# A change to a kernel

A Trainium2 kernel in Tile. Each change is traced through the code before it is run; then its result is given, and at the end why.

## The inputs

From the reference program:

~~~python
kernel_name = 'mk_recurrent_d1_jaxref_r2_9a3359'
_drawn_inputs = setup_inputs
def setup_inputs(seed: int=0):
    np.random.seed(seed)
    _w = jnp.asarray
    def _L0_attn_setup():
        import jax, jax.numpy as jnp
        import numpy as np
        D_MODEL = 512
        N_HEADS = 16
        D_K = D_MODEL // N_HEADS
        WINDOW = 256
        NEG_INF = -1e+30
        key = jax.random.key(seed)
        ks = jax.random.split(key, 9)
        d = D_MODEL
        scale = 0.02
        return {'x': jax.random.normal(ks[0], (1, 1024, d), dtype=jnp.float32), 'Wq': jax.random.normal(ks[1], (d, d), dtype=jnp.float32) * scale, 'bq': jax.random.normal(ks[2], (d,), dtype=jnp.float32) * scale, 'Wk': jax.random.normal(ks[3], (d, d), dtype=jnp.float32) * scale, 'bk': jax.random.normal(ks[4], (d,), dtype=jnp.float32) * scale, 'Wv': jax.random.normal(ks[5], (d, d), dtype=jnp.float32) * scale, 'bv': jax.random.normal(ks[6], (d,), dtype=jnp.float32) * scale, 'Wo': jax.random.normal(ks[7], (d, d), dtype=jnp.float32) * scale, 'bo': jax.random.normal(ks[8], (d,), dtype=jnp.float32) * scale}
    _L0_attn_in = _L0_attn_setup()
    def _L0_ffn_setup():
        import jax, jax.numpy as jnp
        import numpy as np
        MAX_VAL = 100.0
        key = jax.random.key(seed)
        k1, k2, k3 = jax.random.split(key, 3)
        B, S, D_IN, D_OUT = (4, 4096, 512, 512)
        x = jax.random.normal(k1, (B, S, D_IN), dtype=jnp.float32)
        weights = jax.random.normal(k2, (D_OUT, D_IN), dtype=jnp.float32)
        scale = jnp.ones((D_OUT,), dtype=jnp.float32)
        bias = jax.random.normal(k3, (D_OUT,), dtype=jnp.float32)
        return {'x': x, 'weights': weights, 'scale': scale, 'bias': bias}
    _L0_ffn_in = _L0_ffn_setup()
    _d = {'L0_attn_x': _L0_attn_in['x'], 'L0_attn_Wq': _L0_attn_in['Wq'], 'L0_attn_bq': _L0_attn_in['bq'], 'L0_attn_Wk': _L0_attn_in['Wk'], 'L0_attn_bk': _L0_attn_in['bk'], 'L0_attn_Wv': _L0_attn_in['Wv'], 'L0_attn_bv': _L0_attn_in['bv'], 'L0_attn_Wo': _L0_attn_in['Wo'], 'L0_attn_bo': _L0_attn_in['bo'], 'L0_ffn_weights': _L0_ffn_in['weights'], 'L0_ffn_scale': _L0_ffn_in['scale'], 'L0_ffn_bias': _L0_ffn_in['bias']}
    _x0 = _d['L0_attn_x']
    _d['L0_attn_x'] = jax.random.normal(jax.random.fold_in(jax.random.key(seed), 1), (8, 1024, 512), dtype=_x0.dtype)
    del _x0
    return _d
def setup_inputs(seed=0):
    import zlib
    import numpy as np
    out = dict(_drawn_inputs(seed))
    spreads = {'L0_ffn_scale': (1.0, 0.2)}
    factors = {'L0_attn_bq': 22.212, 'L0_attn_bk': 64.0, 'L0_ffn_bias': 3.253}
    for name, (base, spread) in spreads.items():
        noise = np.random.default_rng([zlib.crc32(name.encode()), seed]).standard_normal(out[name].shape)
        drawn = base * np.exp(spread * noise) if base else spread * noise
        out[name] = jnp.asarray(drawn.astype(out[name].dtype))
    for name, factor in factors.items():
        out[name] = (out[name] * factor).astype(out[name].dtype)
    return out
~~~

## The kernel

This version passes the check below.

~~~python
import math
from contextlib import ExitStack
import concourse.bass as bass
import concourse.tile as tile
from concourse import mybir
from concourse.masks import make_identity
from concourse._compat import with_exitstack
F32 = mybir.dt.float32
F32R = mybir.dt.float32r
BF16 = mybir.dt.bfloat16
AF = mybir.ActivationFunctionType
ALU = mybir.AluOpType
AX = mybir.AxisListType
P = 128
B = 8
L = 1024
D = 512
H = 16
DK = D // H
WINDOW = 256
NT = L // P
NC = D // P
NH = P // DK
HALF = 512
EPS = 1e-5
MAX_VAL = 100.0
MASKED = -1e30
LOWEST = -3.0e38
SCALE = 1.0 / math.sqrt(DK)
NW = L // WINDOW
MT = P // NW
assert MT == 32 and DK == 32 and NW == 4
S_QUADS = [
    [(4, 0, 512)],
    [(5, 0, 512)],
    [(6, 0, 512)],
    [(7, 0, 512)],
    [(7, 512, 1024)],
    [(4, 512, 640), (6, 512, 896)],
    [(5, 512, 768), (1, 0, 256)],
    [(3, 0, 512)],
    [(0, 0, 128), (2, 0, 384)],
]
T_QUADS = [
    [(1, 0, 0)],
    [(1, 1, 0)],
    [(1, 2, 0)],
    [(1, 3, 0)],
    [(1, 4, 0)],
    [(1, 5, 128), (1, 7, 384)],
    [(1, 6, 256), (0, 2, 256)],
    [(0, 0, 0)],
    [(0, 1, 128), (0, 3, 384)],
]
NQ = len(T_QUADS)
assert NQ == len(S_QUADS)
FIRST = {1: 0, 0: 6}
LAST = {1: 6, 0: 8}
TOTAL = {1: 0, 0: 7}
@with_exitstack
def tile_gated_window_attention(
    ctx: ExitStack,
    tc: tile.TileContext,
    x: bass.AP,
    wq: bass.AP,
    bq: bass.AP,
    wk: bass.AP,
    bk: bass.AP,
    wv: bass.AP,
    bv: bass.AP,
    wo: bass.AP,
    bo: bass.AP,
    fw: bass.AP,
    fscale: bass.AP,
    fbias: bass.AP,
    out: bass.AP,
):
    nc = tc.nc
    PSUM = bass.MemoryType.PSUM
    def pool(name, bufs, **kw):
        return ctx.enter_context(tc.tile_pool(name=name, bufs=bufs, **kw))
    const = pool("const", 1)
    xpool = pool("xpool", 5)
    xres = pool("xres", 3)
    seq = pool("seq", 2)
    vpool = pool("vpool", 12)
    qk = pool("qk", 3)
    heads = pool("heads", 6)
    probs = pool("probs", 2)
    total = pool("total", 1)
    tmp = pool("tmp", 5)
    parts = pool("parts", 1)
    rows_p = pool("rows", 1)
    small = pool("small", 4)
    spill = pool("spill", 2, space=bass.MemoryType.DRAM)
    ps_q = pool("ps_q", 1, space=PSUM)
    ps_a = pool("ps_a", 2, space=PSUM)
    ps_t = pool("ps_t", 2, space=PSUM)
    ctx.enter_context(tc.manual_schedule())
    def head_rows(h):
        return slice(h * DK, (h + 1) * DK)
    def bank(name, dtype=F32, n=512):
        return ps_t.tile([P, n], dtype, tag="bank", name=name)
    def temp(name):
        return tmp.tile([P, D], F32, tag="tmp", name=name)
    def tokens(a, b, it):
        return a[b].rearrange("(w m) d -> m w d", w=NW)[it * MT : (it + 1) * MT]
    xt = {}
    def load_x(b, it, queue=nc.sync):
        where, tag = (vpool, "v") if (b, it // 4) == (0, 1) else (xpool, "x")
        t = where.tile([P, D], F32, tag=tag, name=f"x_{b}_{it}")
        queue.dma_start(t, tokens(x, b, it))
        xt[b, it] = t
    staged = {}
    def fetch_weight(name, src, tiles, queues):
        staged[name] = [t[:, o, :] for t in tiles for o in range(t.shape[1])]
        n = D // len(tiles)
        for i, t in enumerate(tiles):
            queues[i % len(queues)].dma_start(t, src[i * n : (i + 1) * n, :].rearrange("(o p) d -> p o d", p=P))
    def chunks(where, tag, name):
        t = where.tile([P, NC, D], F32, tag=tag, name=name)
        return [t[:, 0:2, :], t[:, 2:4, :]]
    for it in range(4):
        load_x(0, it, (nc.sync, nc.scalar)[it % 2])
        if it == 1:
            fetch_weight("wk", wk, chunks(probs, "p", "wk_st"), [nc.sync, nc.scalar])
    bias_r = temp("bias_r")[0 : 3 * NC, 0:P]
    for i, src in enumerate((bq, bk, bv)):
        nc.sync.dma_start(bias_r[i * NC : (i + 1) * NC, :], src.rearrange("(c p) -> c p", p=P))
    bias_c = const.tile([P, 3 * NC], F32, name="bias_c")
    bq_c, bk_c, bv_c = (bias_c[:, i * NC : (i + 1) * NC] for i in range(3))
    for it in range(4, NT):
        load_x(0, it)
    fetch_weight("wq", wq, chunks(probs, "p", "wq_st"), [nc.sync])
    fetch_weight("wv", wv, chunks(total, "total1", "wv_st"), [nc.sync])
    fetch_weight("fw", fw, chunks(total, "total0", "fw_st"), [nc.sync])
    rows = {}
    for name, src in (("fscale", fscale), ("fbias", fbias), ("bo", bo)):
        t = const.tile([P, D], F32, name=f"{name}_r")
        nc.sync.dma_start(t, src.partition_broadcast(P))
        rows[name] = t
    fetch_weight(
        "wo", wo,
        [heads.tile([P, 1, D], F32, tag="a0", name=f"wo_st_{o}") for o in range(NC)], [nc.sync],
    )
    ident = const.tile([P, P], F32, name="ident")
    make_identity(nc, ident)
    identb = const.tile([P, P], BF16, name="identb")
    neg_half = const.tile([P, 4], F32, name="neg_half")
    nc.gpsimd.memset(neg_half, -0.5)
    ones = const.tile([P, DK], F32, name="ones")
    nc.gpsimd.memset(ones, 1.0)
    neg1 = const.tile([P, P], BF16, name="neg1")
    nc.gpsimd.memset(neg1, -1.0)
    after = const.tile([P, P], BF16, name="after")
    place_of = const.tile([P, P], BF16, name="place_of")
    stage = temp("stage")[:, 0:P]
    nc.gpsimd.memset(after, 0.0)
    nc.gpsimd.memset(stage, 0.0)
    for h in range(NH):
        own = after[h * MT : (h + 1) * MT, :].rearrange("r (m w) -> r m w", w=NW)
        nc.gpsimd.affine_select(
            out=own, in_=own, compare_op=ALU.is_ge, fill=MASKED, base=0,
            pattern=[[-1, MT], [0, NW]], channel_multiplier=1,
        )
    def more_constants():
        nc.vector.tensor_copy(identb, ident)
        for h in range(NH):
            own = slice(h * MT, (h + 1) * MT)
            nc.vector.tensor_copy(
                stage[own, :].rearrange("r (m w) -> r m w", w=NW),
                ident[own, own].unsqueeze(2).to_broadcast([MT, MT, NW]),
            )
        nc.vector.tensor_copy(place_of, stage)
    class Work:
        def __init__(
            self, cost, run, split=None, edge=False, late=False, ready=None, turn=False,
            opens=False, closes=False, slow=False,
        ):
            self.cost, self.run, self.split = cost, run, split
            self.edge, self.late, self.turn = edge or turn, late, turn
            self.opens, self.closes, self.slow = opens, closes, closes and slow
            self.ready = ready or (lambda: True)
            self.early = False
    wT, turned = {}, set()
    copies = [0]
    def evacuate(dst, src):
        copies[0] += 1
        if copies[0] % 2:
            nc.vector.tensor_copy(dst, src)
        else:
            nc.scalar.copy(dst, src)
    def turn_weight(name):
        def turn(c):
            if c == 0:
                wT[name] = const.tile(
                    [P, NC, D], F32R if name == "fw" else F32, name=f"{name}T"
                )
            dst = wT[name]
            if name == "wk":
                if c == 0:
                    staged["quad"] = ps_q.tile([P, NH, 512], F32, tag="quad", name="wkT")
                ps = staged["quad"][:, c, :]
            else:
                ps = bank(f"{name}T_{c}")
            for o in range(NC):
                nc.tensor.transpose(
                    ps[:, o * P : (o + 1) * P], staged[name][o][:, c * P : (c + 1) * P], ident
                )
            if name == "fw":
                sg = temp(f"sign_{c}")
                nc.vector.tensor_scalar(sg, ps, 0.0, 2.0, ALU.is_ge, ALU.mult)
                nc.vector.tensor_scalar(dst[:, c, :], sg, -1.0, None, ALU.add)
            elif name == "wo":
                nc.scalar.mul(dst[:, c, :], ps, 0.5)
                turned.add(("wo", c))
            elif name == "wk":
                staged["copy", c] = lambda: (
                    nc.vector.tensor_copy(dst[:, c, :], ps) if c % 2
                    else nc.scalar.copy(dst[:, c, :], ps)
                )
            else:
                evacuate(dst[:, c, :], ps)
        return [lambda c=c: turn(c) for c in range(NC)]
    xnT, scaled, normed = {}, set(), set()
    def norm_work(b, half):
        its = range(4 * half, 4 * half + 4)
        mv, rstd, shift_by = {}, {}, {}
        def stats(i, it):
            if i == 0:
                mv[0] = small.tile([P, 4, 2], F32, tag="mv", name=f"mv_{b}_{half}")
            st = small.tile([P, 6], F32, tag="st", name=f"st_{b}_{it}")
            nc.vector.bn_stats(st, xt[b, it])
            nc.vector.bn_aggr(mv[0][:, i, :], st)
        def scale(lo=0, hi=4):
            if lo == 0:
                rstd[0] = small.tile([P, 4], F32, tag="rstd", name=f"rstd_{b}_{half}")
            r = rstd[0][:, lo:hi]
            nc.gpsimd.tensor_scalar(r, mv[0][:, lo:hi, 1], EPS, None, ALU.add)
            nc.gpsimd.tensor_tensor(r, r, neg_half[:, lo:hi], ALU.pow)
            if b == 0:
                return
            shift_by[0] = small.tile([P, 4], F32, tag="nmr", name=f"nmr_{b}_{half}")
            scaled.add((b, half))
            nc.gpsimd.tensor_tensor(shift_by[0], mv[0][:, :, 0], rstd[0], ALU.mult)
            nc.gpsimd.tensor_scalar(shift_by[0], shift_by[0], -1.0, None, ALU.mult)
        def normalise(i, it):
            x = xt[b, it]
            normed.add((b, it))
            if b == 0:
                nc.vector.tensor_scalar(
                    x, x, mv[0][:, i, 0:1], rstd[0][:, i : i + 1], ALU.subtract, ALU.mult
                )
                return
            nc.scalar.activation(
                x, x, AF.Identity, bias=shift_by[0][:, i : i + 1], scale=rstd[0][:, i : i + 1]
            )
        def turn(i, it):
            if (b, half) not in xnT:
                xnT[b, half] = seq.tile([P, NC, HALF], F32, tag="xnT", name=f"xnT_{b}_{half}")
            turned.add((b, it))
            ps = bank(f"xnT_ps_{b}_{it}")
            x = xt.pop((b, it))
            normed.discard((b, it))
            for c in range(NC):
                nc.tensor.transpose(ps[:, c * P : (c + 1) * P], x[:, c * P : (c + 1) * P], ident)
            nc.scalar.copy(
                xnT[b, half][:, :, i * P : (i + 1) * P], ps.rearrange("p (c t) -> p c t", c=NC)
            )
        return (
            [lambda i=i, it=it: stats(i, it) for i, it in enumerate(its)],
            scale,
            [lambda i=i, it=it: normalise(i, it) for i, it in enumerate(its)],
            [lambda i=i, it=it: turn(i, it) for i, it in enumerate(its)],
        )
    def xn_cols(b, it):
        return xnT[b, it // 4][:, :, (it % 4) * P : (it % 4 + 1) * P]
    vt, qt, kt, gd = {}, {}, {}, {}
    def product(name, pairs, cost, after, ready=None, slow=False):
        hold = []
        n = len(pairs)
        def chunk(i, lo=0, hi=512):
            if i == 0 and lo == 0:
                hold.append(bank(name))
            lhsT, rhs = pairs[i]()
            for q in range(NH):
                cols = head_rows(q)
                nc.tensor.matmul(
                    hold[0][cols, lo:hi], lhsT=lhsT[:, cols], rhs=rhs[:, lo:hi],
                    start=(i == 0 and lo == 0), stop=(i == n - 1), skip_group_check=True,
                )
            if i == n - 1 and hi == 512:
                after(hold[0])
        def work(i):
            def piece(lo, hi, split=None):
                return Work(
                    (hi - lo) / 512 * cost, lambda: chunk(i, lo, hi), split, ready=ready,
                    opens=i == 0 and lo == 0, closes=i == n - 1 and hi == 512, slow=slow,
                )
            def split(part):
                at = min(max(64 * math.ceil(part / cost * 8 - 0.3), 192), 320)
                return [piece(0, at), piece(at, 512)]
            return piece(0, 512, split)
        return [work(i) for i in range(n)]
    def values_work(b, it):
        def after(ps):
            vt[b, it] = vpool.tile([P, D], F32, tag="v", name=f"v_{b}_{it}")
            nc.scalar.copy(vt[b, it], ps)
        return product(
            f"v_ps_{b}_{it}",
            [(lambda c=c: (xn_cols(b, it)[:, c, :], wT["wv"][:, c, :])) for c in range(NC)],
            0.86,
            after,
            lambda: (b, it) in turned,
        )
    def heads_work(b, g, half, which):
        w, bias, into = {"q": ("wq", bq_c, qt), "k": ("wk", bk_c, kt)}[which]
        def after(ps):
            if (b, g) not in into:
                into[b, g] = qk.tile([P, L], F32, tag=which, name=f"{which}_{b}_{g}")
            nc.scalar.activation(
                into[b, g][:, half * HALF : (half + 1) * HALF], ps, AF.Identity,
                bias=bias[:, g : g + 1], scale=1.0,
            )
        return product(
            f"{which}_ps_{b}_{g}_{half}",
            [
                (lambda c=c: (wT[w][:, c, g * P : (g + 1) * P], xnT[b, half][:, c, :]))
                for c in range(NC)
            ],
            0.86,
            after,
            lambda: all((b, half * 4 + i) in turned for i in range(4)),
        )
    def gate_work(b, it, plain=False):
        part, y, t = {}, {}, {}
        def split():
            src = xn_cols(b, it)
            for i in range(2):
                part[i] = parts.tile([P, NC, P], F32R, tag=f"x{i}", name=f"x{i}_{b}_{it}", bufs=2)
            nc.scalar.copy(part[0], src)
            nc.gpsimd.tensor_tensor(part[1], src, part[0].bitcast(F32), ALU.subtract)
        def after(ps):
            y[0] = temp(f"y_{b}_{it}")
            nc.vector.tensor_tensor(ps, ps, rows["fscale"], ALU.mult)
            nc.vector.tensor_tensor(y[0], ps, rows["fbias"], ALU.add)
            nc.gpsimd.tensor_scalar(y[0], y[0], MAX_VAL, -MAX_VAL, ALU.min, ALU.max)
        def squash():
            t[0] = temp(f"t_{b}_{it}")
            nc.scalar.activation(t[0], y[0], AF.Tanh, scale=0.5)
        def finish():
            nc.vector.scalar_tensor_tensor(t[0], t[0], 1.0, y[0], ALU.add, ALU.mult)
            if b not in gd:
                gd[b] = spill.tile([NT, P, D], F32, tag="g", name=f"g_{b}")
            nc.sync.dma_start(gd[b][it], t[0])
        squash = Work(0, squash, ready=lambda: 0 in y)
        finish = Work(0, finish, ready=lambda: 0 in t)
        hold = []
        def passes(i):
            if i == 0:
                hold.append(bank(f"y_ps_{b}_{it}"))
            for c in range(NC):
                nc.tensor.matmul(
                    hold[0], lhsT=part[i][:, c, :], rhs=wT["fw"][:, c, :],
                    start=(i == 0 and c == 0), stop=(i == 1 and c == NC - 1),
                )
            if i:
                after(hold[0])
        def both():
            passes(0)
            passes(1)
        if plain:
            main = product(
                f"y_ps_{b}_{it}",
                [(lambda c=c: (xn_cols(b, it)[:, c, :], wT["fw"].bitcast(F32)[:, c, :]))
                 for c in range(NC)],
                0.86,
                after,
                slow=True,
            )
            return None, main, squash, finish
        halves = [
            Work(1.0, lambda: passes(0), edge=True, ready=lambda: bool(part), opens=True),
            Work(1.0, lambda: passes(1), ready=lambda: bool(hold), closes=True, slow=True),
        ]
        main = Work(
            2.0, both, lambda _: halves, edge=True, ready=lambda: bool(part),
            opens=True, closes=True, slow=True,
        )
        split = Work(0, split, ready=lambda: (b, it) in turned)
        return split, [main], squash, finish
    mt = const.tile([P, NT, P], BF16, name="mt")
    nc.gpsimd.memset(mt, 0.0)
    pm = const.tile([P, 2, NT, NH], F32, name="pm")
    nc.gpsimd.memset(pm, LOWEST)
    shift = {}
    def quad(name):
        return ps_q.tile([P, NH, 512], F32, tag="quad", name=name)
    def maxima_quad(b, g, n):
        sc = quad(f"s_{b}_{g}_{n}")
        at, masked = 0, []
        for i, lo, hi in S_QUADS[n]:
            at += hi - lo
            if lo <= i * P < hi:
                masked.append(at // P - 1)
        if masked:
            step = max(masked[-1] - masked[0], 1)
            for h in range(NH):
                rows_h = after[head_rows(h), :].unsqueeze(1)
                nc.tensor.matmul(
                    sc[:, h, :].rearrange("p (a t) -> p a t", t=P)[:, masked[0] :: step, :],
                    lhsT=place_of[head_rows(h), :],
                    rhs=rows_h.to_broadcast([MT, len(masked), P]),
                    start=True,
                    stop=False,
                    skip_group_check=True,
                )
        at = 0
        for i, lo, hi in S_QUADS[n]:
            w = hi - lo
            for h in range(NH):
                nc.tensor.matmul(
                    sc[:, h, at : at + w],
                    lhsT=qt[b, g][head_rows(h), i * P : (i + 1) * P],
                    rhs=kt[b, g][head_rows(h), lo:hi],
                    start=(at == 0 and not masked),
                    stop=True,
                    skip_group_check=True,
                )
            at += w
        at = 0
        for i, lo, hi in S_QUADS[n]:
            w = hi - lo
            nc.vector.tensor_reduce(
                pm[:, 0 if lo == 0 else 1, i, :], sc[:, :, at : at + w], AX.X, ALU.max
            )
            at += w
    def shift_parts(half):
        its = slice(half * 4, half * 4 + 4)
        m = small.tile([P, 4, NH, 4], F32, tag="m", name="m", bufs=2)
        part = mt.rearrange("p i (h r) -> p i h r", h=NH)[:, its]
        both = pm.rearrange("p c i h -> p i h c")[:, its]
        def reduce(out, of, op=ALU.add, **kw):
            with nc.allow_low_precision(reason="parts of a maximum, together exact"):
                nc.vector.tensor_reduce(out, of, AX.X, op, **kw)
        reduce(m[:, :, :, 0], both, ALU.max)
        reduce(part[:, :, :, 0], both, ALU.max)
        reduce(m[:, :, :, 1], part[:, :, :, 0:1], negate=True)
        reduce(m[:, :, :, 2], m[:, :, :, 0:2])
        reduce(part[:, :, :, 1], m[:, :, :, 0:2])
        reduce(m[:, :, :, 3], part[:, :, :, 1:2], negate=True)
        reduce(part[:, :, :, 2], m[:, :, :, 2:4])
    def shift_rows(b, g, half):
        ps = bank(f"mT_ps_{b}_{g}_{half}")
        for i in range(4):
            for h in range(NH):
                nc.tensor.matmul(
                    ps[head_rows(h), i * P : (i + 1) * P],
                    lhsT=mt[:, half * 4 + i, head_rows(h)], rhs=identb,
                    start=(i == 0), stop=True, skip_group_check=True,
                )
        t = rows_p.tile([P, HALF], BF16, tag=f"shift{half}", name=f"shift_{b}_{g}_{half}")
        nc.scalar.copy(t, ps)
        shift[b, g, half] = t
    def segments(n):
        at, segs = 0, []
        for f, j, lo in T_QUADS[n]:
            segs.append((f, j, lo, HALF - lo, at))
            at += HALF - lo
        return segs, at
    pts = {}
    def probs_quad(b, g, n):
        segs, width = segments(n)
        sc = quad(f"t_{b}_{g}_{n}")
        for k, (f, j, lo, w, at) in enumerate(segs):
            for h in range(NH):
                r = slice(h * DK, h * DK + 3)
                nc.tensor.matmul(
                    sc[:, h, at : at + w],
                    lhsT=neg1[r, :],
                    rhs=shift[b, g, f][r, lo : lo + w],
                    start=(k == 0),
                    stop=False,
                    skip_group_check=True,
                )
        for f, j, lo, w, at in segs:
            if j * P >= f * HALF:
                for h in range(NH):
                    nc.tensor.matmul(
                        sc[:, h, at : at + P],
                        lhsT=after[head_rows(h), :],
                        rhs=place_of[head_rows(h), :],
                        start=False,
                        stop=False,
                        skip_group_check=True,
                    )
        for f, j, lo, w, at in segs:
            q0 = f * HALF + lo
            for h in range(NH):
                nc.tensor.matmul(
                    sc[:, h, at : at + w],
                    lhsT=kt[b, g][head_rows(h), j * P : (j + 1) * P],
                    rhs=qt[b, g][head_rows(h), q0 : q0 + w],
                    start=False,
                    stop=True,
                    skip_group_check=True,
                )
        into = [f for f in (0, 1) if TOTAL[f] == n]
        if into:
            pt = total.tile([P, NH, HALF], F32, tag=f"total{into[0]}", name=f"p_{b}_{g}_{n}")
        else:
            pt = probs.tile([P, NH, HALF], F32, tag="p", name=f"p_{b}_{g}_{n}")
        nc.scalar.activation(pt[:, :, :width], sc[:, :, :width], AF.Exp, scale=SCALE)
        pts[b, g, n] = pt
    av = {}
    aT = {}
    def attend_quad(b, g, n):
        segs, _ = segments(n)
        for k, (f, j, lo, w, at) in enumerate(segs):
            first = n == FIRST[f]
            if first:
                av[b, g, f] = ps_a.tile([P, HALF], F32, tag="av", name=f"av_{b}_{g}_{f}")
            for h in range(NH):
                nc.tensor.matmul(
                    av[b, g, f][head_rows(h), lo : lo + w],
                    lhsT=vt[b, j][:, g * P + h * DK : g * P + (h + 1) * DK],
                    rhs=pts[b, g, n][:, h, at : at + w],
                    start=first,
                    stop=(n == LAST[f] and all(s[0] != f for s in segs[k + 1 :])),
                    skip_group_check=True,
                )
    def add_probs(b, g, n, held=False):
        def add(f, m, lo, w, at):
            t, p = pts[b, g, TOTAL[f]], pts[b, g, m]
            n_at_once = max(HALF // w, 1)
            for h in range(0, NH, n_at_once):
                hs = slice(h, h + n_at_once)
                nc.gpsimd.tensor_tensor(
                    t[:, hs, lo : lo + w], t[:, hs, lo : lo + w], p[:, hs, at : at + w], ALU.add
                )
        for f, j, lo, w, at in segments(n)[0]:
            if n > TOTAL[f] and not held:
                add(f, n, lo, w, at)
        for f in (0, 1):
            if n == TOTAL[f] and held:
                for early in range(FIRST[f], n):
                    for f2, j, lo, w, at in segments(early)[0]:
                        if f2 == f:
                            add(f, early, lo, w, at)
    def keep_sum(b, g, f, ps):
        aT[b, g, f] = heads.tile([P, HALF], F32, tag=f"a{f}", name=f"aT_{b}_{g}_{f}")
        nc.scalar.copy(aT[b, g, f], ps)
    def sum_keys(b, g, f):
        ps = bank(f"sum_{b}_{g}_{f}")
        for h in range(NH):
            nc.tensor.matmul(
                ps[head_rows(h), :],
                lhsT=ones,
                rhs=pts[b, g, TOTAL[f]][:, h, :],
                start=True,
                stop=True,
                skip_group_check=True,
            )
        keep_sum(b, g, f, ps)
    sums = {}
    def sum_quad(b, g, n):
        segs, _ = segments(n)
        for k, (f, j, lo, w, at) in enumerate(segs):
            first = n == FIRST[f]
            last = n == LAST[f] and all(s[0] != f for s in segs[k + 1 :])
            if first:
                sums[f] = bank(f"sum_{b}_{g}_{f}")
            for h in range(NH):
                nc.tensor.matmul(
                    sums[f][head_rows(h), lo : lo + w],
                    lhsT=ones,
                    rhs=pts[b, g, n][:, h, at : at + w],
                    start=first,
                    stop=last,
                    skip_group_check=True,
                )
            if last:
                keep_sum(b, g, f, sums[f])
    def invert(b, g, f, part):
        r = aT[b, g, f][:, part * P : (part + 1) * P]
        nc.vector.reciprocal(r, r)
    def normalise_heads(b, g, f, part=None):
        cols = slice(0, HALF) if part is None else slice(part * P, (part + 1) * P)
        nc.vector.tensor_tensor(
            aT[b, g, f][:, cols], av[b, g, f][:, cols], aT[b, g, f][:, cols], ALU.mult
        )
    back = {}
    def output_work(b, it):
        def fetch():
            g = xres.tile([P, D], F32, tag="io", name=f"gb_{b}_{it}")
            nc.sync.dma_start(g, gd[b][it])
            where, tag = (xres, "io") if b + 1 < B else (xpool, "x")
            xr = where.tile([P, D], F32, tag=tag, name=f"xb_{b}_{it}")
            nc.sync.dma_start(xr, tokens(x, b, it))
            back[it] = g, xr
        def after(ps):
            gb, xr = back.pop(it)
            s = temp(f"s_{b}_{it}")
            nc.vector.tensor_tensor(ps, ps, rows["bo"], ALU.add)
            nc.vector.tensor_tensor(s, ps, gb, ALU.mult)
            nc.gpsimd.tensor_tensor(s, s, xr, ALU.add)
            nc.sync.dma_start(tokens(out, b, it), s)
        pairs = [
            (lambda g=g: (aT[b, g, it // 4][:, (it % 4) * P : (it % 4 + 1) * P], wT["wo"][:, g, :]))
            for g in range(NC)
        ]
        return fetch, product(f"o_ps_{b}_{it}", pairs, 0.86, after, lambda: it in back, True)
    def last_output(b, it):
        gb, xr = back.pop(it)
        s = temp(f"s_{b}_{it}")
        def ahead():
            nc.gpsimd.tensor_tensor(s, gb, rows["bo"], ALU.mult)
            nc.gpsimd.tensor_tensor(xr, xr, s, ALU.add)
        def rest():
            for part, queue in enumerate((nc.sync, nc.scalar)):
                at = slice(part * 256, part * 256 + 256)
                ps = bank(f"o_ps_{b}_{it}_{part}")
                for g in range(NC):
                    for h in range(NH):
                        cols = slice((it % 4) * P + h * DK, (it % 4) * P + (h + 1) * DK)
                        nc.tensor.matmul(
                            ps[head_rows(h), 0:256],
                            lhsT=aT[b, g, it // 4][:, cols],
                            rhs=wT["wo"][:, g, at],
                            start=(g == 0),
                            stop=(g == NC - 1),
                            skip_group_check=True,
                        )
                nc.vector.tensor_tensor(s[:, at], ps[:, 0:256], gb[:, at], ALU.mult)
                nc.vector.tensor_tensor(s[:, at], s[:, at], xr[:, at], ALU.add)
                queue.dma_start(tokens(out, b, it)[:, :, at], s[:, at])
        return ahead, rest
    def row_work():
        wide = []
        def spread():
            wide.append(temp("bvb").rearrange("p (c t) -> p c t", c=NC))
            nc.vector.tensor_copy(wide[0], bv_c.unsqueeze(2).to_broadcast([P, NC, P]))
        def after(ps):
            nc.vector.scalar_tensor_tensor(rows["bo"], rows["bo"], 0.5, ps, ALU.mult, ALU.add)
        return spread, product(
            "bo_ps", [(lambda c=c: (wide[0][:, c, :], wT["wo"][:, c, :])) for c in range(NC)], 0.86, after,
            lambda: bool(wide) and all(("wo", c) in turned for c in range(NC)), True,
        )
    STEADY = (
        "V4 G2 V5 q20 | V7 G3 V6 k20 q21 G4 k21",
        "O4 G5 O5 | q30 N0 k30 O6 q31 G6 k31 G7",
        "N1 O7 O0 | O1 k00' V0' q00' O2 O3 q01'",
        "k01' V1' | q11' G0' V2' k10' G1' V3' k11' q10'",
    )
    OPENING = (
        "V2 G0 V3 V4 G1 V5 V7 V6 G2 k20 q21 k21",
        "G3 q20 q30 N0 k30 | G4 q31 G5 k31 G6 V0'",
        "G7 N1 W0 V1' W1 | k00' W2 q00' W3 V2' V3' q01'",
        "k01' G0' | q11' k10' R G1' k11' q10'",
    )
    CLOSING = (
        "V4 V5 | q20 V7 V6 k20 q21 k21",
        "O4 O5 | q30 k30 O6 q31 O7 k31",
        "H2 O0 H3 O1 H4 O2 H5 O3 H6 H7 |",
        "-",
    )
    class Block:
        def __init__(self, at, main):
            self.at, self.main, self.head, self.tail = at, main, [], []
            self.early = False
        def work(self):
            def free(fns):
                return [fn if isinstance(fn, Work) else Work(0, fn) for fn in fns]
            works = free(self.head) + self.main + free(self.tail)
            for w in works:
                w.early = self.early
            return works
    blocks, links = [], []
    def link(i, fn, tail=False):
        links.append((i, fn, tail))
    def plan(b, g, text):
        for word in text.split():
            kind, number = word[0], word.strip("'")[1:]
            bb = b + word.count("'")
            i = len(blocks)
            if kind == "|":
                for block in blocks:
                    block.early = block.early or block.at == (b, g)
                continue
            if kind == "N":
                half = int(number)
                stats, scale, normalise, turn = norm_work(b + 1, half)
                for k in range(4):
                    done = lambda key=(b + 1, 4 * half + k): key in normed
                    there = lambda key=(b + 1, 4 * half + k): key in xt
                    link(
                        i - 5 + (2 + k // 2 if half else 0) + k // 2,
                        Work(0, stats[k], late=True, ready=there),
                    )
                    by = lambda key=(b + 1, half): key in scaled
                    link(i + half + max(1, k), Work(0, normalise[k], ready=by))
                    link(i + half + 2 + k, Work(0.5, turn[k], turn=True, ready=done))
                link(i - 2 + 2 * half, Work(0, scale, late=True, ready=there))
                continue
            if kind == "-":
                main = []
            elif kind in "qk":
                main = heads_work(bb, int(number[0]), int(number[1]), kind)
            elif kind == "V":
                main = values_work(bb, int(number))
            elif kind == "W":
                main = [Work(0.5, turn_weight("wo")[int(number)], turn=True)]
            elif kind == "R":
                spread, main = row_work()
                link(i - 3, spread)
            elif kind == "O":
                fetch, main = output_work(b - 1, int(number))
                link(i - 1, fetch)
            else:
                split, main, squash, finish = gate_work(bb, int(number), kind == "H")
                if split is not None:
                    link(i - 3, split)
                later = 1 if b in (0, B - 1) else 0
                link(i + 2 + later, squash)
                link(i + 3 + later, finish)
            blocks.append(Block((b, g), main))
    for b in range(B):
        for g in range(NC):
            n0 = len(blocks)
            plan(b, g, (OPENING if b == 0 else STEADY if b + 1 < B else CLOSING)[g])
            if b + 1 == B:
                continue
            if g == 0:
                for it in range(4):
                    link(n0 + 1 + it, lambda b=b, it=it: load_x(b + 1, it))
            elif g == 1:
                for k in range(4):
                    ready = lambda key=(b + 1, k - 1): key[1] < 0 or key in turned
                    fn = lambda b=b, it=4 + k: load_x(b + 1, it)
                    link(n0 + 5 + k, Work(0, fn, ready=ready), True)
    for i, fn, tail in links:
        block = blocks[min(max(i, 0), len(blocks) - 1)]
        if isinstance(fn, Work) and fn.cost:
            block.main.insert(len(block.main) - 1, fn)
        elif tail or i >= len(blocks):
            block.tail.append(fn)
        else:
            block.head.append(fn)
    def beside(b, g):
        return [work for block in blocks if block.at == (b, g) for work in block.work()]
    class Beside:
        def __init__(self, work, own):
            self.work = list(work)
            self.own = list(own)
        def share(self):
            even = (sum(w.cost for w in self.work) + sum(self.own)) / len(self.own)
            return even - self.own.pop(0)
        def closes_slowly(self, want):
            for w in self.work:
                want -= w.cost
                if w.slow or want < 0:
                    return w.slow and want > -0.1
            return False
        def turn_ahead(self):
            i = next((i for i, w in enumerate(self.work) if w.turn), None)
            if i is None or not self.work[i].ready():
                return 0
            cost = 0.0
            for w in self.work:
                cost += 0 if w.turn else w.cost
                if cost > 2.4:
                    return 0
                if w.cost and not w.ready():
                    w = self.work.pop(i)
                    w.run()
                    return w.cost
            return 0
        def fill(self, want, kept=None, early=False, turns=1):
            spent, edge, put_off = 0.0, [], []
            since, slow, next_open = 9.0, False, False
            while self.work:
                w = self.work[0]
                if early and not w.early:
                    break
                free = w.cost == 0
                if not (free or w.turn or w.ready()):
                    while edge:
                        edge.pop(0).run()
                if not w.ready() or w.turn and turns < 1:
                    if not (free or w.turn):
                        break
                    turns = 0 if w.turn else turns
                    put_off.append(self.work.pop(0))
                    continue
                if w.late:
                    behind.append(w)
                elif free and kept is not None:
                    kept.append(w)
                elif free or spent + w.cost <= want + 0.1:
                    if w.edge:
                        edge.append(w)
                    else:
                        w.run()
                elif spent > want - (0.3 if w.cost == 1 else 0.1):
                    break
                elif w.split:
                    self.work[0:1] = w.split(want - spent)
                    for part in self.work[:2]:
                        part.early = w.early
                    continue
                elif w.edge:
                    edge.append(w)
                else:
                    w.run()
                if w.opens:
                    next_open = since < 9
                since += w.cost
                if w.closes:
                    since, slow, next_open = 0.0, w.slow, False
                turns -= w.turn
                spent += w.cost
                self.work.pop(0)
            again = []
            for w in edge:
                if w.turn and next_open and (slow or since < 0.8):
                    again.append(w)
                else:
                    w.run()
            self.work[0:0] = again + put_off
            if again:
                spent -= sum(w.cost for w in again)
                spent += self.fill(want - spent, kept, early, 0)
            return spent
    behind = []
    sides = {}
    def side(b, g):
        if (b, g) not in sides:
            old = (b, g) != (0, 0)
            own = [0.35, 0, 0.86 * old, 0, 0, 0, 0, 0.35, 0.86]
            sides[b, g] = Beside(beside(b, g), own)
        return sides[b, g]
    norms = [norm_work(0, half) for half in range(2)]
    warm = ps_a.tile([P, 512], F32, tag="av", name="warm")
    def idle_turns(n):
        for _ in range(n):
            nc.tensor.transpose(warm[:, 0:P], ident, ident)
    idle_turns(36)
    stats, scale, normalise, turn = norms[0]
    key_turns, first_keys = turn_weight("wk"), heads_work(0, 0, 0, "k")
    first_keys = [w.split(0.43) for w in first_keys]
    stats[0]()
    stats[1]()
    scale(0, 2)
    for k in range(2):
        normalise[k]()
    for k in range(2):
        turn[k]()
    idle_turns(4)
    for c in range(NC):
        key_turns[c]()
    staged["copy", 0]()
    stats[2]()
    staged["copy", 2]()
    staged["copy", 1]()
    staged["copy", 3]()
    stats[3]()
    scale(2, 4)
    for k in range(2, 4):
        normalise[k]()
    for low, _ in first_keys:
        low.run()
    ps = ps_a.tile([P, 512], F32, tag="av", name="bias_ps")
    nc.tensor.transpose(ps[:, 0 : 3 * NC], bias_r, ident[0 : 3 * NC, 0 : 3 * NC])
    nc.scalar.copy(bias_c, ps[:, 0 : 3 * NC])
    idle_turns(6)
    for k in range(2, 4):
        turn[k]()
        idle_turns(4)
    for _, high in first_keys:
        high.run()
    more_constants()
    stats, scale = norms[1][:2]
    for k in range(0, 4, 2):
        stats[k]()
        stats[k + 1]()
        scale(k, k + 2)
    for fn in turn_weight("wq"):
        fn()
    for w in heads_work(0, 0, 0, "q"):
        w.run()
    for k in range(4):
        norms[1][2][k]()
        norms[1][3][k]()
    for w in heads_work(0, 0, 1, "q"):
        w.run()
    def woven(works, turns):
        turns = [Work(0.5, fn) for fn in turns]
        return works[:2] + turns[:1] + works[2:] + turns[1:]
    wv_turns, fw_turns = turn_weight("wv"), turn_weight("fw")
    start = heads_work(0, 0, 1, "k")
    start += woven(heads_work(0, 1, 1, "q"), wv_turns[:2])
    start += woven(heads_work(0, 1, 0, "k"), wv_turns[2:])
    start += values_work(0, 0)
    start += woven(heads_work(0, 1, 1, "k"), fw_turns[:2])
    start += woven(heads_work(0, 1, 0, "q"), fw_turns[2:])
    start += values_work(0, 1)
    start = Beside(start, [0] * NQ)
    for n in range(NQ):
        maxima_quad(0, 0, n)
        if n == 6:
            shift_parts(1)
        if n == NQ - 1:
            shift_parts(0)
        start.fill(start.share())
        if n == 7:
            shift_rows(0, 0, 1)
    start.fill(1e9)
    steps = [(b, g, n) for b in range(B) for g in range(NC) for n in range(NQ)]
    for s, (b, g, n) in enumerate(steps):
        last = (b, g) == (B - 1, NC - 1)
        nxt = None if last else (b, g + 1) if g + 1 < NC else (b + 1, 0)
        old = None if (b, g) == (0, 0) else (b, g - 1) if g else (b - 1, NC - 1)
        turn = {0: (b, g, 0), 7: (*nxt, 1) if nxt else None}.get(n)
        add = {LAST[1] + 2: None if last else (b, g, 1), 2: (*old, 0) if old else None}.get(n)
        now, kept = side(b, g), []
        mine = now.own[0]
        share = now.share()
        line = [now, side(*nxt)] if nxt else [now]
        def fill(want, kept=None, turns=1):
            spent = 0.0
            for one in line:
                if spent < want - 0.1:
                    spent += one.fill(want - spent, kept, one is not now, turns)
                if any(w.cost and not w.turn for w in one.work):
                    break
            return spent
        probs_quad(b, g, n)
        if s:
            attend_quad(*steps[s - 1])
            if last and n:
                sum_quad(*steps[s - 1])
            else:
                add_probs(*steps[s - 1], held=True)
        if add:
            sum_keys(*add)
            invert(*add, 0)
        if n == 0 and old is not None:
            invert(*old, 1, 2)
            invert(*old, 1, 3)
        first = nxt is not None and turn and now.closes_slowly(1.2 - mine)
        if first:
            shift_rows(*turn)
        want = max(1.2 + 0.86 * (s == 0) - mine, 0.0) if nxt else share
        spent = fill(want, kept, 0)
        if nxt and spent < want - 0.5:
            spent += fill(want - spent, kept)
        share -= spent
        if turn and not first:
            shift_rows(*turn)
        if nxt is not None:
            maxima_quad(*nxt, n)
            if n == 6:
                shift_parts(1)
            if n == 8:
                shift_parts(0)
        if not last:
            add_probs(b, g, n)
        if add:
            invert(*add, 1)
        if old is not None:
            if n == 0:
                normalise_heads(*old, 1)
            if n == 3:
                invert(*old, 0, 2)
                invert(*old, 0, 3)
            if n == 4:
                normalise_heads(*old, 0)
        if last and n == LAST[1] + 1:
            for part in range(4):
                invert(b, g, 1, part)
            normalise_heads(b, g, 1)
        for w in kept:
            w.run()
        spent = now.fill(1e9) if n == NQ - 1 else 0.0
        if nxt:
            want = max(share, 2.45 if len(S_QUADS[n]) > 1 else 2.35) - spent
            turned_now = now.turn_ahead()
            want -= turned_now
            want -= fill(want, turns=0 if turned_now else 1)
            if want > 0.5:
                want -= fill(want, turns=2)
        if n == NQ - 1:
            if nxt:
                for w in now.work:
                    w.early = True
                side(*nxt).work[0:0] = now.work
            continue
        for w in behind[:2]:
            w.run()
        del behind[:2]
    b, g = B - 1, NC - 1
    attend_quad(b, g, NQ - 1)
    sum_quad(b, g, NQ - 1)
    units = {it: output_work(b, it) for it in range(NT)}
    order = (4, 5, 6, 7, 0, 1, 2, 3)
    for it in order[:2]:
        units[it][0]()
    for i, it in enumerate(order):
        if i + 2 < NT:
            units[order[i + 2]][0]()
        if i + 1 < NT and order[i + 1] < 4:
            invert(b, g, 0, order[i + 1])
            normalise_heads(b, g, 0, order[i + 1])
        if it == order[-1]:
            rest()
            continue
        if it == order[-2]:
            ahead, rest = last_output(b, order[-1])
            ahead()
        for w in units[it][1]:
            w.run()
_INS = [
    "L0_attn_x",
    "L0_attn_Wq",
    "L0_attn_bq",
    "L0_attn_Wk",
    "L0_attn_bk",
    "L0_attn_Wv",
    "L0_attn_bv",
    "L0_attn_Wo",
    "L0_attn_bo",
    "L0_ffn_weights",
    "L0_ffn_scale",
    "L0_ffn_bias",
]
_OUTS = [((B, L, D), "float32")]
def kernel(**inputs):
    import numpy as _np
    import concourse.bacc as _bacc
    import concourse.tile as _tile
    from concourse import mybir as _mybir
    from concourse.bass_utils import run_bass_kernel_spmd as _run
    nc = _bacc.Bacc("TRN2", target_bir_lowering=False, num_devices=1)
    arrays, args = {}, []
    for name in _INS:
        a = _np.ascontiguousarray(inputs[name])
        arrays[f"in_{name}_dram"] = a
        args.append(
            nc.dram_tensor(
                f"in_{name}_dram", a.shape, _mybir.dt.from_np(a.dtype), kind="ExternalInput"
            ).ap()
        )
    for i, (shape, dtype) in enumerate(_OUTS):
        dt = _mybir.dt.from_np(_np.dtype(dtype))
        args.append(nc.dram_tensor(f"out_{i}_dram", shape, dt, kind="ExternalOutput").ap())
    with _tile.TileContext(nc) as tc:
        tile_gated_window_attention(tc, *args)
    r = _run(nc, [arrays], core_ids=[0])
    got = tuple(r.results[0][f"out_{i}_dram"] for i in range(len(_OUTS)))
    return got[0]
~~~

## The check

Each version is built for the chip and then run in the instruction-level simulator with its race detector on. The run must end, and the outputs must be finite and agree with the reference within bounds. A version can fail by a data race, a semaphore race, a deadlock, NaN or inf, wrong values, a read of memory that it has not written, or a refusal by the build. The simulator fills memory that was never written with NaN and refuses most reads of bytes that still belong to an earlier tile. Tile gives a tile its slot at its first write; tiles of one tag take their slots in the order in which the code first writes them, while other ready work may be reordered; a deadlock over slots is found when the kernel is built.

## Change 1, to the kernel above

~~~diff
--- before.py
+++ after.py
@@ -631,8 +631,8 @@
                             stop=(g == NC - 1),
                             skip_group_check=True,
                         )
-                nc.vector.tensor_tensor(s[:, at], ps[:, 0:256], gb[:, at], ALU.mult)
-                nc.vector.tensor_tensor(s[:, at], s[:, at], xr[:, at], ALU.add)
+                nc.vector.tensor_tensor(ps[:, 0:256], ps[:, 0:256], gb[:, at], ALU.mult)
+                nc.vector.tensor_tensor(s[:, at], ps[:, 0:256], xr[:, at], ALU.add)
                 queue.dma_start(tokens(out, b, it)[:, :, at], s[:, at])
         return ahead, rest
     def row_work():
@@ -658,10 +658,11 @@
         "G7 N1 W0 V1' W1 | k00' W2 q00' W3 V2' V3' q01'",
         "k01' G0' | q11' k10' R G1' k11' q10'",
     )
+    BEFORE_LAST = STEADY[:3] + ("k01' V1' | q11' G0' V2' k10' V3' k11' q10'",)
     CLOSING = (
         "V4 V5 | q20 V7 V6 k20 q21 k21",
         "O4 O5 | q30 k30 O6 q31 O7 k31",
-        "H2 O0 H3 O1 H4 O2 H5 O3 H6 H7 |",
+        "H2 H1 O0 H3 O1 H4 O2 H5 O3 H6 H7 |",
         "-",
     )
     class Block:
@@ -724,10 +725,11 @@
                 link(i + 2 + later, squash)
                 link(i + 3 + later, finish)
             blocks.append(Block((b, g), main))
+    PLANS = [OPENING] + [STEADY] * (B - 3) + [BEFORE_LAST, CLOSING]
     for b in range(B):
         for g in range(NC):
             n0 = len(blocks)
-            plan(b, g, (OPENING if b == 0 else STEADY if b + 1 < B else CLOSING)[g])
+            plan(b, g, PLANS[b][g])
             if b + 1 == B:
                 continue
             if g == 0:
~~~

### Trace

1. Hunks in order. (a) `last_output.rest`: the first multiply now writes `ps[:, 0:256]` (tag `bank`, 2 slots) instead of `s[:, at]`; the add reads it and writes `s[:, at]`. (b) `BEFORE_LAST`: the first three STEADY strings plus a fourth without `G1'`. (c) `CLOSING[2]` gains `H1` after `H2`. (d) `PLANS` replaces the conditional choice. Tags touched include `tmp` (5), `bank` (2), `io` (3), `v` (12), DRAM `g` (2).

2. Hunk (a), operands. Each vector op has one PSUM input (`ps`) and one SBUF input (`gb` or `xr`). The output is fp32 into PSUM; the Trainium skill's PSUM page permits 4-byte VectorE writes and at most one PSUM tensor input. In-place with identical patterns is elementwise. All 256 columns and 128 partitions of `ps` are written first: four g, four `head_rows(h)`, start at g=0 in each quadrant.

3. Hunk (a), order. `ahead` writes `s` and reads it on gpsimd; the new first write to `s` in `rest` is the add, which also reads `xr`, the later gpsimd result, so it follows both. Part 1 writes `s[:, 256:512]` while part 0's DMA reads 0:256: disjoint. The two parts use separate bank tiles, so matmuls of part 1 do not share a bank with the vector work of part 0. Value: ps·gb + (xr + gb·bo), as before. Closed.

4. Hunk (d). `[OPENING] + [STEADY] * 5 + [BEFORE_LAST, CLOSING]` has 8 entries; index 6 is BEFORE_LAST, index 7 CLOSING. Each has four strings.

5. Is every gate of batch 7 produced exactly once? `G0'` from b=6, then H2 H1 H3 H4 H5 H6 H7: rows 0 to 7. `gd[7]` is still created by `G0'`'s finish. `gd[7][1]` is written by H1's finish; its only reader is `units[1][0]` after the step loop. Written first.

6. H1's inputs. `xn_cols(7, 1)` reads `xnT[7, 0]`. `seq` has 2 slots and no batch 8 tile takes one; H2 reads the same tile. `wT["fw"].bitcast(F32)` is the path the other H blocks take, in plain fp32, so values hold.

7. Links. With later=1, H2 (block 0) squashes at block 3 and finishes at 4; H1 (block 1) at 4 and 5. O0's fetch sits at block 1, O1's at 3. At the end, H5 (block 7) finishes at block 11, the `-` block; H6 and H7 go to its tail, in order squash, finish, squash, finish.

8. Can five `tmp` slots deadlock? Allocation order: y2, y1, s0, t2, y3, t1. The links put H2's finish before H1's squash in block 4's head, so y2 is released by an earlier vector op. An older s7 in the rotation needs only its output DMA. `kept` delays free work but preserves its order, and the kept fill is at most about 1.2, while a product costs 3.44. Middle: t1, s1, finish1, y4, t3, s2, finish3. Never more than five tied to later code.

9. `io`: O0's gb and xr are consumed in block 2, before O1's fetch at block 3. Heads: the seventh live `a0` tile, aT[7,2,0], comes at (7,3) n=2; O0 to O3 are drained by `now.fill(1e9)` at (7,2) n=8. Closed.

10. Does lighter (6,3) pull early `V4` too soon for `v`? Its products cost 8·3.44 + 2 = 29.52, formerly 31.52. Minimum demand over nine steps is about 8.4 + 21.45 = 29.8, so at most a little spills, around n=8. The slot of vt[6,4] is released by `attend_quad` of n=4, issued in step 5; vt[6,0] by that of n=7, issued at the start of step 8. V4's copy comes after both. A possible earlier pull of k01' or V1' into (6,2) is limited because that block holds 32.96.

11. Are later reads still fed? `k01'` is first in (6,3), finished by step 1; `maxima_quad(7,0,4)` needs it at step 4. q11', k10', k11', q10' are drained at n=8 before (7,0). V2' and V3' likewise.

12. Could a product reach (7,3), where `sums[1]` and `sums[0]` hold both banks at n=6? (7,2) now costs 37.84, but `fill(1e9)` at n=8 runs all products; O readiness is met by fetches run inline. Only free tanh and gate stores remain.

13. Weighing: no fault found. The riskiest new access is the late write of `gd[7][1]` and its temporaries; it is closed by finish linked at `i + 3 + later`, ahead of the final fetch. The residual risk is slot pacing. Forecast: it should pass.

Verdict before the run: it passes the check (chance of passing: 88 in 100).

### Result

The version passed the check.

## Why change 1 passed

A near version deadlocked:

~~~text
DeadlockException: Deadlock detected!
Tile t_7_1_21648 (needed by I-21649, InstActivation from kernel.py::350) is waiting for a slot of tag 'tmp' of pool 'tmp' (bufs=5); all of that tag's slots are held by t_7_6_21644, t_7_7_21646, y_7_1_21640, y_7_6_21458, y_7_7_21555.
Tile t_7_3_3_21678 (needed by I-21679, InstMatmult from kernel.py::478) is waiting for a slot of tag 'quad' of pool 'ps_q' (bufs=1); all of that tag's slots are held by t_7_3_2_21650.
If the tiles on a line above must be live at the same time, raise bufs= for their tag or give some of them another tag.
  line 1058, in kernel: with _tile.TileContext(nc) as tc:
~~~

From that version to this one:

~~~diff
--- before.py
+++ after.py
@@ -663,6 +663,6 @@
         "V4 V5 | q20 V7 V6 k20 q21 k21",
         "O4 O5 | q30 k30 O6 q31 O7 k31",
-        "H2 O0 H3 O1 H4 O2 H5 O3 H6 H7",
-        "H1",
+        "H2 H1 O0 H3 O1 H4 O2 H5 O3 H6 H7 |",
+        "-",
     )
     class Block:
@@ -704,5 +704,7 @@
                 link(i - 2 + 2 * half, Work(0, scale, late=True, ready=there))
                 continue
-            if kind in "qk":
+            if kind == "-":
+                main = []
+            elif kind in "qk":
                 main = heads_work(bb, int(number[0]), int(number[1]), kind)
             elif kind == "V":
@@ -951,6 +953,4 @@
         if first:
             shift_rows(*turn)
-        if not nxt:
-            share = 1.72 if n < 2 else 0.0
         want = max(1.2 + 0.86 * (s == 0) - mine, 0.0) if nxt else share
         spent = fill(want, kept, 0)
~~~

The likeliest break was the `tmp` pool's five slots. `fill` moves ready free work into `kept`, but a finish waits on `0 in t`; while its squash sits unrun in `kept`, the finish goes to `put_off`. Tanhs can therefore be issued together, ahead of the finishes that release their y tiles.

In the near version H1 was the only block of group (7,3). Its tail held the squashes of H6, H7 and H1 with their finishes. The kept fill at n=1 closed H1, kept three squashes and put off three finishes. The message shows it: t_7_6_21644, t_7_7_21646 and t_7_1_21648 come two ids apart, before quad t_7_3_2_21650. Three y and two t tiles hold the five slots, so the third t waits on a finish placed later. The build found this, so no program existed.

Here `"H2 H1 O0 H3 O1 H4 O2 H5 O3 H6 H7 |"` puts H1 second, so its squash and finish are linked to O1 and H4, in (7,2). The `"-"` tail keeps only H6 and H7; H5's ready finish precedes them. At worst y6, y7, t6, t7 and a t5 being stored fill exactly five slots. The rule comes from the code (`bufs`, `kept`, `ready`) and the message.

On a chip. No chip run of this version is shown, and a pass in the simulator leaves that open.

The trace in hindsight. Steps 7 and 8 decide: H1's tanh and finish move early, and `tmp` is counted. Step 8 is false in "`kept` delays free work but preserves its order": a finish whose squash is kept is not ready and goes to `put_off`, so the `"-"` tail, linked squash, finish, squash, finish as step 7 says, can run squash, squash, finish, finish. That is what sank the near version. Step 8's middle sequence still holds, since a 3.44 product separates those links. The tail itself was never counted; it peaks at five of five. The recounts 29.52, 29.8, 32.96 and 37.84 stand. The pass settles the doubts over slot pacing in `tmp`, `io` and `v` as far as the check goes.

To carry over. When a plan moves work whose temporaries are allocated in one deferred callback and released in another, replay the deferral list with its `ready` tests and count live slots in the order actually issued, the final tail included.
